# Fused cross-attention and FP4 feed-forward layer in raw Bass, with hand-placed semaphores, a two-tile software pipeline and a dynamic loop on every engine

A Trainium2 kernel in raw Bass, reviewed for correctness before it was run.

## The reference

~~~python
import numpy as np
import jax
import jax.numpy as jnp
def _softmax(x, axis=-1):
    return jax.nn.softmax(x, axis=axis)
def _gelu(x):
    return jax.nn.gelu(x, approximate=True)
def _silu(x):
    return jax.nn.silu(x)
def _sigmoid(x):
    return jax.nn.sigmoid(x)
def _layernorm(x, axis=-1, eps=1e-05):
    m = jnp.mean(x, axis=axis, keepdims=True)
    v = jnp.var(x, axis=axis, keepdims=True)
    return (x - m) / jnp.sqrt(v + eps)
def _scatter_add(tgt, idx, src, axis=0):
    return tgt.at[idx].add(src)
def _segment_sum(src, seg, n):
    return jax.ops.segment_sum(src, seg, n)
kernel_name = 'mk_xattn_ffn_d1_seqx_r2_65e051'
def setup_inputs(seed: int=0):
    np.random.seed(seed)
    _w = jnp.asarray
    def _rec_inputs():
        import jax
        import jax.numpy as jnp
        _rk = jax.random.key(seed)
        x = -0.000125 + 0.9999 * jax.random.normal(jax.random.fold_in(_rk, 1), (32, 256, 512), jnp.float32)
        _lenS = 256 - jax.random.randint(jax.random.fold_in(_rk, 7), (32,), 0, max(1, 256 // 4) + 1, jnp.int32)
        _lenS2 = 256 - jax.random.randint(jax.random.fold_in(_rk, 8), (32,), 0, max(1, 256 // 4) + 1, jnp.int32)
        _ctx_1024P = jax.random.normal(jax.random.fold_in(_rk, 11), (32, 16, 512), jnp.float32)
        _ctx_1024c = jax.random.dirichlet(jax.random.fold_in(_rk, 511), 0.3 * jnp.ones((16,), jnp.float32), (32, 256))
        _ctx_1024t = jnp.einsum('bsk,bkd->bsd', _ctx_1024c, _ctx_1024P)
        _ctx_1024t = _ctx_1024t * jax.lax.rsqrt(jnp.mean(jnp.square(_ctx_1024t)) + 1e-12) * 0.953939
        ctx_1024 = -1.52775e-05 + 0.999936 * (_ctx_1024t + 0.3 * jax.random.normal(jax.random.fold_in(_rk, 611), (32, 256, 512), jnp.float32))
        return (x, ctx_1024)
    x, ctx_1024 = _rec_inputs()
    def _L0_xattn_setup():
        import jax, jax.numpy as jnp
        import numpy as np
        G = 8
        SCALE = 0.125
        RESID = 1.0
        EPS = 1e-05
        key = jax.random.key(seed)
        ks = jax.random.split(key, 9)
        B, C, D = (64, 256, 512)
        s = 0.02
        return {'inp_q': jax.random.normal(ks[0], (B, C, D), jnp.float32), 'inp_k': jax.random.normal(ks[1], (B, C, D), jnp.float32), 'inp_v': jax.random.normal(ks[2], (B, C, D), jnp.float32), 'Wt': jax.random.normal(ks[3], (C, C), jnp.float32) * s, 'Wp': jax.random.normal(ks[4], (C, C), jnp.float32) * s, 'Wg': jax.random.normal(ks[5], (C, C), jnp.float32) * s, 'Wz': jax.random.normal(ks[6], (G, C // G, C // G), jnp.float32) * s, 'gamma': jax.random.normal(ks[7], (C,), jnp.float32), 'beta': jax.random.normal(ks[8], (C,), jnp.float32)}
    _L0_xattn_all = _L0_xattn_setup()
    _L0_xattn_in = {k: v for k, v in _L0_xattn_all.items() if k in ('Wt', 'Wp', 'Wg', 'Wz', 'gamma', 'beta')}
    del _L0_xattn_all
    def _L0_ffn_setup():
        import jax, jax.numpy as jnp
        import numpy as np
        BLOCK = 16
        _GRID = jnp.array([0.0, 0.5, 1.0, 1.5, 2.0, 3.0, 4.0, 6.0], dtype=jnp.float32)
        _MID = jnp.array([0.25, 0.75, 1.25, 1.75, 2.5, 3.5, 5.0], dtype=jnp.float32)
        def fp4_quant_dequant(x):
            shape = x.shape
            xb = x.reshape(shape[:-1] + (shape[-1] // BLOCK, BLOCK))
            scale = jnp.max(jnp.abs(xb), axis=-1, keepdims=True) / 6.0
            scale = jnp.maximum(scale, jnp.float32(1e-12))
            xn = xb / scale
            idx = jnp.searchsorted(_MID, jnp.abs(xn))
            q = _GRID[idx] * jnp.sign(xn) * scale
            return q.reshape(shape)
        def fp4_linear(x, w):
            xq = fp4_quant_dequant(x)
            wq = fp4_quant_dequant(w)
            return jnp.einsum('bsk,nk->bsn', xq, wq)
        key = jax.random.key(seed)
        k1, k2, k3, k4 = jax.random.split(key, 4)
        H, I = (512, 1408)
        x = jax.random.normal(k1, (4, 2048, H), dtype=jnp.float32)
        w_gate = jax.random.normal(k2, (I, H), dtype=jnp.float32) * 0.02
        w_up = jax.random.normal(k3, (I, H), dtype=jnp.float32) * 0.02
        w_down = jax.random.normal(k4, (H, I), dtype=jnp.float32) * 0.02
        return {'x': x, 'w_gate': w_gate, 'w_up': w_up, 'w_down': w_down}
    _L0_ffn_all = _L0_ffn_setup()
    _L0_ffn_in = {k: v for k, v in _L0_ffn_all.items() if k in ('w_gate', 'w_up', 'w_down')}
    del _L0_ffn_all
    return {'x': x, 'ctx_1024': ctx_1024, 'L0_xattn_Wt': _L0_xattn_in['Wt'], 'L0_xattn_Wp': _L0_xattn_in['Wp'], 'L0_xattn_Wg': _L0_xattn_in['Wg'], 'L0_xattn_Wz': _L0_xattn_in['Wz'], 'L0_xattn_gamma': _L0_xattn_in['gamma'], 'L0_xattn_beta': _L0_xattn_in['beta'], 'L0_ffn_w_gate': _L0_ffn_in['w_gate'], 'L0_ffn_w_up': _L0_ffn_in['w_up'], 'L0_ffn_w_down': _L0_ffn_in['w_down']}
def reference(x, ctx_1024, L0_xattn_Wt, L0_xattn_Wp, L0_xattn_Wg, L0_xattn_Wz, L0_xattn_gamma, L0_xattn_beta, L0_ffn_w_gate, L0_ffn_w_up, L0_ffn_w_down):
    import jax
    import jax.numpy as jnp
    def _L0_xattn_ref(inp_q, inp_k, inp_v, Wt, Wp, Wg, Wz, gamma, beta):
        import jax, jax.numpy as jnp
        import numpy as np
        G = 8
        SCALE = 0.125
        RESID = 1.0
        EPS = 1e-05
        b, C, d = inp_v.shape
        cg = C // G
        t = jnp.einsum('oc,bcd->bod', Wt, inp_v)
        p = jnp.einsum('oc,bcd->bod', Wp, inp_q)
        g = jnp.einsum('oc,bcd->bod', Wg, inp_k)
        tg = t.reshape(b, G, cg, d)
        pg = p.reshape(b, G, cg, d)
        gg = g.reshape(b, G, cg, d)
        att = jnp.einsum('bgcd,bgcd->bg', pg, gg) * SCALE
        x = att[:, :, None, None] * tg
        x = jnp.einsum('goc,bgcd->bgod', Wz, x)
        mean = x.mean(axis=(2, 3), keepdims=True)
        var = x.var(axis=(2, 3), keepdims=True)
        xn = (x - mean) / jnp.sqrt(var + EPS)
        xn = xn.reshape(b, C, d) * gamma[None, :, None] + beta[None, :, None]
        return xn + inp_v * RESID
    def _L0_ffn_ref(x, w_gate, w_up, w_down):
        import jax, jax.numpy as jnp
        import numpy as np
        BLOCK = 16
        _GRID = jnp.array([0.0, 0.5, 1.0, 1.5, 2.0, 3.0, 4.0, 6.0], dtype=jnp.float32)
        _MID = jnp.array([0.25, 0.75, 1.25, 1.75, 2.5, 3.5, 5.0], dtype=jnp.float32)
        def fp4_quant_dequant(x):
            shape = x.shape
            xb = x.reshape(shape[:-1] + (shape[-1] // BLOCK, BLOCK))
            scale = jnp.max(jnp.abs(xb), axis=-1, keepdims=True) / 6.0
            scale = jnp.maximum(scale, jnp.float32(1e-12))
            xn = xb / scale
            idx = jnp.searchsorted(_MID, jnp.abs(xn))
            q = _GRID[idx] * jnp.sign(xn) * scale
            return q.reshape(shape)
        def fp4_linear(x, w):
            xq = fp4_quant_dequant(x)
            wq = fp4_quant_dequant(w)
            return jnp.einsum('bsk,nk->bsn', xq, wq)
        gate = fp4_linear(x, w_gate)
        y = fp4_linear(x, w_up)
        h = jax.nn.silu(gate) * y
        return fp4_linear(h, w_down)
    x = x + _L0_xattn_ref(_layernorm(x, axis=-1), ctx_1024, ctx_1024, L0_xattn_Wt, L0_xattn_Wp, L0_xattn_Wg, L0_xattn_Wz, L0_xattn_gamma, L0_xattn_beta)
    x = x + _L0_ffn_ref(_layernorm(x, axis=-1), L0_ffn_w_gate, L0_ffn_w_up, L0_ffn_w_down)
    return x
_drawn_inputs = setup_inputs
def setup_inputs(seed=0):
    import zlib
    import numpy as np
    out = dict(_drawn_inputs(seed))
    spreads = {}
    factors = {}
    for name, (base, spread) in spreads.items():
        noise = np.random.default_rng([zlib.crc32(name.encode()), seed]).standard_normal(out[name].shape)
        drawn = base * np.exp(spread * noise) if base else spread * noise
        out[name] = jnp.asarray(drawn.astype(out[name].dtype))
    for name, factor in factors.items():
        out[name] = (out[name] * factor).astype(out[name].dtype)
    return out
~~~

## The kernel

A first version; none has passed the check yet.

The kernel runs the whole layer for 32 batches as 64 tiles of 128 channels, with each tile's attention computed two tiles ahead of its feed-forward. `Wz` and `Wt` are folded into one matrix, and the group norm is rebuilt from row statistics averaged by a block-diagonal matmul. FP4 rounding uses an exponent mask and a magic-number add, and the quantised operands are split into fp16 high and low halves so that three fp16 matmuls replace an fp32 one. Weights are quantised, transposed and kept in SBUF before the main loop starts.

~~~python
from contextlib import ExitStack
import concourse.bass as bass
from concourse import mybir
P = 128
F32 = mybir.dt.float32
F16 = mybir.dt.float16
U32 = mybir.dt.uint32
ALU = mybir.AluOpType
ACT = mybir.ActivationFunctionType
AX_X = mybir.AxisListType.X
RMAX = bass.bass_isa.ReduceOp.max
BLK = 16
EPS = 1e-5
SCALE = 0.125
SIXTH = 1.0 / 6.0
TINY = 1e-12
EXPONENT = 0x7F800000
SNAP = 1.5 * 2.0 ** 22
SNAP_BELOW = 1.0 - 2.0 ** -22
XS = 2.0 ** 8
QS = 2.0 ** 10
def at_least(eng, sem, n):
    if isinstance(n, int) and n <= 0:
        return
    eng.wait_ge(sem, n)
def wait_apart(eng, always, sem, n):
    eng.wait_ge(always, 1)
    eng.wait_ge(sem, n)
def build(nc, x, ctx_in, Wt, Wp, Wg, Wz, gamma, beta, w_gate, w_up, w_down, out):
    NB, C, D = x.shape
    H = w_gate.shape[0]
    G = Wz.shape[0]
    CG = C // G
    HT = C // P
    NT = NB * HT
    KD = D // P
    KH = H // P
    GROUPS = 4
    GW = H // GROUPS
    XB, HB = D // BLK, H // BLK
    SETS = [(0, 4), (4, 4), (8, 3)]
    assert HT == 2 and KD == 4 and KH == 11 and GW <= 512 and GW % BLK == 0 and CG == 32
    WCOLS = KD * H
    WCH = WCOLS // H
    with ExitStack() as stack:
        def sb(name, shape, dt=F32):
            return stack.enter_context(nc.sbuf_tensor(name, shape, dt))
        def psum(name, shape, dt=F32):
            return stack.enter_context(nc.psum_tensor(name, shape, dt))
        def sem(name):
            return stack.enter_context(nc.semaphore(name))
        pairs = psum("pairs", [P, 2, 2, 512])
        tbank = psum("tbank", [P, 2, 4, P])
        obank = psum("obank", [P, D])
        ubank = psum("ubank", [P, D])
        ident = sb("ident", [P, P])
        gmean = sb("gmean", [P, P])
        minus_half = sb("minus_half", [P, 2])
        eps_col = sb("eps_col", [P, 2])
        snap_minus = sb("snap_minus", [P, 1])
        gb = sb("gb", [P, 2, HT])
        w_nat = sb("w_nat", [P, 3, HT, C])
        wz_bd = sb("wz_bd", [P, HT, P])
        wzT = sb("wzT", [P, HT, P])
        wpT = sb("wpT", [P, HT, C])
        wgT = sb("wgT", [P, HT, C])
        wuT = sb("wuT", [P, HT, C])
        w1 = [[sb(f"w_{n}_{part}", [P, KD, H], F16) for part in ("hi", "lo")] for n in ("gate", "up")]
        w2 = [sb(f"w_down_{part}", [P, KH, D], F16) for part in ("hi", "lo")]
        raw = [sb(f"raw{n}", [P, WCOLS]) for n in range(2)]
        w_amax = sb("w_amax", [P, WCOLS // BLK])
        w_scale = [sb(f"w_scale{n}", [P, WCOLS // BLK]) for n in range(2)]
        w_rinv = [sb(f"w_rinv{n}", [P, WCOLS // BLK]) for n in range(2)]
        w_max = sb("w_max", [P, 3, 2])
        w_pow = sb("w_pow", [P, 3, 2])
        w_unit = sb("w_unit", [P, 3])
        x_in = sb("x_in", [P, HT, D])
        c_in = sb("c_in", [P, HT, D])
        xc = sb("xc", [P, HT, D])
        q = sb("q", [P, HT, D])
        ln1_st = sb("ln1_st", [P, HT, 6])
        ln1_mv = sb("ln1_mv", [P, HT, 2])
        ln1_rs = sb("ln1_rs", [P, HT, 2])
        p_sb = sb("p_sb", [P, D])
        u_sb = sb("u_sb", [P, D])
        u_st = sb("u_st", [P, 6])
        rowst = sb("rowst", [P, 3])
        grp = sb("grp", [P, 3])
        att = sb("att", [P, 12])
        ln2_st = sb("ln2_st", [P, 6])
        ln2_mv = sb("ln2_mv", [P, 2])
        ln2_rs = sb("ln2_rs", [P, 2])
        v_sb = sb("v_sb", [P, D])
        x1 = sb("x1", [P, 4, D])
        xn = sb("xn", [P, D])
        xm = sb("xm", [P, D])
        xq = sb("xq", [P, D])
        x_amax = sb("x_amax", [P, XB])
        x_scale = sb("x_scale", [P, XB])
        x_rinv = sb("x_rinv", [P, XB])
        xT = [[sb(f"xT{s}_{part}", [P, KD, P], F16) for part in ("hi", "lo")] for s in range(2)]
        silu = sb("silu", [P, 2, GW])
        h = sb("h", [P, H])
        hm = sb("hm", [P, H])
        hq = sb("hq", [P, H])
        h_amax = sb("h_amax", [P, HB])
        h_scale = sb("h_scale", [P, HB])
        h_rinv = sb("h_rinv", [P, HB])
        h_unit = sb("h_unit", [P, HB])
        h_row = sb("h_row", [P, 2])
        h_pow = sb("h_pow", [P, 2])
        o_unit = sb("o_unit", [P, 2])
        hT_parts = sb("hT_parts", [P, 2, KH, P], F16)
        hT = [hT_parts[:, part] for part in range(2)]
        o_sb = sb("o_sb", [P, 2, D])
        wy = (h[:, :], hq[:, :])
        wm = (hm[:, :], hT_parts[:].rearrange("p a k n -> p (a k n)").bitcast(F32))
        consts_made = sem("consts_made")
        ident_made = sem("ident_made")
        diag_zeroed = sem("diag_zeroed")
        vectors_loaded = sem("vectors_loaded")
        attw_loaded = sem("attw_loaded")
        diag_loaded = sem("diag_loaded")
        raw_loaded = [sem(f"raw_loaded{m}") for m in range(3)]
        attw_in_psum = sem("attw_in_psum")
        attw_copied = sem("attw_copied")
        w_amax_done = sem("w_amax_done")
        w_rowmax_done = sem("w_rowmax_done")
        w_allmax_done = sem("w_allmax_done")
        w_scale_done = sem("w_scale_done")
        w_rinv_done = sem("w_rinv_done")
        w_small = sem("w_small")
        w_unit_done = sem("w_unit_done")
        w_y_done = sem("w_y_done")
        w_exp_done = sem("w_exp_done")
        w_snap_done = sem("w_snap_done")
        w_t_done = sem("w_t_done")
        w_r_done = sem("w_r_done")
        w_q_done = sem("w_q_done")
        w_turned = sem("w_turned")
        w_hi_done = sem("w_hi_done")
        w_lo_done = sem("w_lo_done")
        x_loaded = sem("x_loaded")
        c_loaded = sem("c_loaded")
        ln1_stats = sem("ln1_stats")
        ln1_mean = sem("ln1_mean")
        ln1_eps = sem("ln1_eps")
        ln1_rstd = sem("ln1_rstd")
        q_ready = sem("q_ready")
        xc_ready = sem("xc_ready")
        p_done = sem("p_done")
        g_done = sem("g_done")
        u_done = sem("u_done")
        p_copied = sem("p_copied")
        u_copied = sem("u_copied")
        pg_summed = sem("pg_summed")
        u_stats = sem("u_stats")
        rowst_ready = sem("rowst_ready")
        grp_done = sem("grp_done")
        grp_copied = sem("grp_copied")
        sq_steps = sem("sq_steps")
        spread_done = sem("spread_done")
        w_ready = sem("w_ready")
        aff_steps = sem("aff_steps")
        v_ready = sem("v_ready")
        x1_ready = sem("x1_ready")
        ln2_stats = sem("ln2_stats")
        ln2_mean = sem("ln2_mean")
        ln2_eps = sem("ln2_eps")
        ln2_rstd = sem("ln2_rstd")
        xn_ready = sem("xn_ready")
        x_amax_done = sem("x_amax_done")
        x_scale_done = sem("x_scale_done")
        x_rinv_done = sem("x_rinv_done")
        x_y_done = sem("x_y_done")
        x_exp_done = sem("x_exp_done")
        x_snap_done = sem("x_snap_done")
        x_t_done = sem("x_t_done")
        x_r_done = sem("x_r_done")
        xq_ready = sem("xq_ready")
        x_turned = sem("x_turned")
        x_hi_done = sem("x_hi_done")
        x_lo_done = sem("x_lo_done")
        gu_done = sem("gu_done")
        silu_done = sem("silu_done")
        h_done = sem("h_done")
        h_amax_done = sem("h_amax_done")
        h_row_done = sem("h_row_done")
        h_rowscale_done = sem("h_rowscale_done")
        h_pow_done = sem("h_pow_done")
        h_inv_done = sem("h_inv_done")
        h_scale_done = sem("h_scale_done")
        h_rinv_done = sem("h_rinv_done")
        h_unit_done = sem("h_unit_done")
        o_unit_done = sem("o_unit_done")
        h_y_done = sem("h_y_done")
        h_exp_done = sem("h_exp_done")
        h_snap_done = sem("h_snap_done")
        h_t_done = sem("h_t_done")
        h_r_done = sem("h_r_done")
        hq_ready = sem("hq_ready")
        h_turned = sem("h_turned")
        h_hi_done = sem("h_hi_done")
        h_lo_done = sem("h_lo_done")
        o_done = sem("o_done")
        o_ready = sem("o_ready")
        o_written = [sem(f"o_written{s}") for s in range(2)]
        x_dram = x.rearrange("b (h p) d -> b p h d", p=P)
        c_dram = ctx_in.rearrange("b (h p) d -> b p h d", p=P)
        o_dram = out.rearrange("b (h p) d -> (b h) p d", p=P)
        raw_dram = [w_gate.rearrange("(r p) k -> p r k", p=P), w_up.rearrange("(r p) k -> p r k", p=P),
                    w_down.rearrange("(r p) k -> p r k", p=P)]
        def blocks(ap):
            return ap.rearrange("p (b e) -> p b e", e=BLK)
        def over_block(ap):
            n = ap.shape[1]
            return ap.unsqueeze(2).to_broadcast([P, n, BLK])
        weight_sets = []
        for m in range(3):
            if m < 2:
                for r in range(KH):
                    cols = [r * D + k * P for k in range(KD)]
                    weight_sets.append((m, cols, (cols[-1] + P - 1) // H,
                                        [w1[m][part][:, :, r * P:(r + 1) * P] for part in range(2)]))
            else:
                for r in range(KD):
                    for k0, nk in SETS:
                        cols = [r * H + (k0 + k) * P for k in range(nk)]
                        weight_sets.append((m, cols, r,
                                            [w2[part][:, k0:k0 + nk, r * P:(r + 1) * P] for part in range(2)]))
        sets_of_matrix = [sum(1 for s in weight_sets if s[0] <= m) for m in range(3)]
        block = stack.enter_context(nc.Block())
        @block.sync
        def _(sp):
            def load_x(b):
                at_least(sp, q_ready, HT * b)
                at_least(sp, xc_ready, HT * b)
                sp.dma_start(x_in[:], x_dram[b]).then_inc(x_loaded, 16)
            def load_ctx(b):
                at_least(sp, u_done, HT * b)
                at_least(sp, xc_ready, HT * b)
                sp.dma_start(c_in[:], c_dram[b]).then_inc(c_loaded, 16)
            def store(j, s):
                sp.wait_ge(o_ready, j + 1)
                sp.dma_start(o_dram[j], o_sb[:, s, :]).then_inc(o_written[s], 16)
            load_x(0)
            load_ctx(0)
            for n, w in enumerate((Wt, Wp, Wg)):
                sp.dma_start(w_nat[:, n], w.rearrange("(h p) c -> p h c", p=P)).then_inc(attw_loaded, 16)
            with nc.allow_non_contiguous_dma("512 numbers"):
                for n, w in enumerate((gamma, beta)):
                    sp.dma_start(gb[:, n, :], w.rearrange("(h p) -> p h", p=P)).then_inc(vectors_loaded, 16)
            sp.wait_ge(diag_zeroed, 1)
            for g in range(G):
                r = (g % (P // CG)) * CG
                sp.dma_start(wz_bd[r:r + CG, g // (P // CG), r:r + CG], Wz[g]).then_inc(diag_loaded, 16)
            for m in range(2):
                sp.dma_start(raw[m][:].rearrange("p (r k) -> p r k", k=D), raw_dram[m]).then_inc(raw_loaded[m], 16)
            load_x(1)
            load_ctx(1)
            sp.wait_ge(w_turned, sets_of_matrix[0])
            sp.dma_start(raw[0][:].rearrange("p (r k) -> p r k", k=H), raw_dram[2]).then_inc(raw_loaded[2], 16)
            def body(i):
                ahead = not isinstance(i, int) or i + 2 < NB
                for s in range(HT):
                    j = HT * i + s
                    if ahead and s == 0:
                        load_x(i + 2)
                    if ahead and s == 1:
                        load_ctx(i + 2)
                    if not isinstance(j, int) or j > 0:
                        store(j - 1, 1 - s)
            body(0)
            with sp.Fori(1, NB - 2) as i:
                body(i)
            body(NB - 2)
            body(NB - 1)
            store(NT - 1, 1)
            for s in range(2):
                sp.wait_ge(o_written[s], 16 * (NT // 2))
        @block.tensor
        def _(pe):
            def scores(t, s):
                pe.wait_ge(q_ready, (t - s) + HT)
                for n, (wT, src, done) in enumerate(((wpT, q, p_done), (wgT, c_in, g_done), (wuT, c_in, u_done))):
                    if n == 1:
                        pe.wait_ge(c_loaded, (t - s) * (16 // HT) + 16)
                    if n == 2:
                        at_least(pe, u_copied, t)
                        at_least(pe, w_ready, t)
                    dst = ubank[:, :] if n == 2 else pairs[:, s, n, :]
                    for k in range(HT):
                        mm = pe.matmul(dst, wT[:, k, s * P:(s + 1) * P], src[:, k, :], start=(k == 0), stop=(k == HT - 1))
                    mm.then_inc(done, 1)
            def group_means(t):
                pe.wait_ge(u_copied, t + 1)
                pe.wait_ge(pg_summed, t + 1)
                pe.wait_ge(rowst_ready, t + 1)
                pe.matmul(ubank[:, 0:3], gmean[:, :], rowst[:, :], start=True, stop=True).then_inc(grp_done, 1)
            def group_spread(t):
                pe.wait_ge(sq_steps, 2 * t + 2)
                pe.wait_ge(grp_copied, t + 1)
                pe.matmul(ubank[:, 4:5], gmean[:, :], att[:, 1:2], start=True, stop=True).then_inc(spread_done, 1)
            def turn_x(t):
                pe.wait_ge(xq_ready, t + 1)
                for k in range(KD):
                    mm = pe.transpose(tbank[:, 0, k, :], xq[:, k * P:(k + 1) * P], ident[:, :])
                mm.then_inc(x_turned, 1)
            def turn_h(j, r):
                pe.wait_ge(hq_ready, 3 * j + r + 1)
                k0, nk = SETS[r]
                for k in range(nk):
                    mm = pe.transpose(tbank[:, (r + 1) % 2, k, :], hq[:, (k0 + k) * P:(k0 + k + 1) * P], ident[:, :])
                mm.then_inc(h_turned, 1)
            def hidden(j, s, c):
                pair = (s + 1 + c) % 2
                for k in range(KD):
                    for part, wpart in ((0, 0), (0, 1), (1, 0)):
                        for n in range(2):
                            mm = pe.matmul(pairs[:, pair, n, 0:GW], xT[s][part][:, k, :],
                                           w1[n][wpart][:, k, c * GW:(c + 1) * GW],
                                           start=(k == 0 and part == 0 and wpart == 0), stop=(k == KD - 1 and part == 1))
                mm.then_inc(gu_done, 1)
            def output(j):
                at_least(pe, o_ready, j)
                for r, (k0, nk) in enumerate(SETS):
                    pe.wait_ge(h_lo_done, 3 * j + r + 1)
                    for k in range(k0, k0 + nk):
                        for part, wpart in ((0, 0), (0, 1), (1, 0)):
                            mm = pe.matmul(obank[:, :], hT[part][:, k, :], w2[wpart][:, k, :],
                                           start=(k == 0 and part == 0 and wpart == 0), stop=(k == KH - 1 and part == 1))
                mm.then_inc(o_done, 1)
            pe.wait_ge(ident_made, 2)
            pe.wait_ge(attw_loaded, 48)
            for n in range(2):
                for k in range(HT):
                    for s in range(HT):
                        mm = pe.transpose(tbank[:, n, k * HT + s, :], w_nat[:, 1 + n, s, k * P:(k + 1) * P], ident[:, :])
                mm.then_inc(attw_in_psum, 1)
            pe.wait_ge(diag_loaded, 16 * G)
            for s in range(HT):
                mm = pe.transpose(obank[:, s * P:(s + 1) * P], wz_bd[:, s, :], ident[:, :])
            mm.then_inc(attw_in_psum, 1)
            pe.wait_ge(attw_copied, 3)
            for k in range(HT):
                for s in range(HT):
                    mm = pe.matmul(tbank[:, 0, k * HT + s, :], w_nat[:, 0, s, k * P:(k + 1) * P], wzT[:, s, :],
                                   start=True, stop=True)
            mm.then_inc(attw_in_psum, 1)
            pe.wait_ge(attw_copied, 4)
            pe.wait_ge(consts_made, 1)
            for t in range(HT):
                scores(t, t)
                group_means(t)
                group_spread(t)
            turn_x(0)
            pe.wait_ge(x_lo_done, 1)
            for n, (m, cols, chunk, _) in enumerate(weight_sets):
                pe.wait_ge(w_q_done, WCH * m + chunk + 1)
                at_least(pe, w_lo_done, n - 1)
                for k, col in enumerate(cols):
                    mm = pe.transpose(tbank[:, n % 2, k, :], raw[m % 2][:, col:col + P], ident[:, :])
                mm.then_inc(w_turned, 1)
            pe.wait_ge(w_lo_done, len(weight_sets))
            def body(i):
                more = not isinstance(i, int) or i + 1 < NB
                for s in range(HT):
                    j = HT * i + s
                    first = isinstance(j, int) and j == 0
                    if more:
                        at_least(pe, h_done, GROUPS * (j - 1) + 3)
                        scores(j + 2, s)
                    pe.wait_ge(x_lo_done, j + 1)
                    for c in range(GROUPS):
                        if c == 1 and more:
                            pe.wait_ge(pg_summed, j + 3)
                        else:
                            at_least(pe, h_done, GROUPS * j + (c - 1 if c else 0))
                        hidden(j, s, c)
                        if c == 0 and (more or s == 0):
                            at_least(pe, h_lo_done, 3 * (j - 2) + 2)
                            turn_x(j + 1)
                        if c > 0 and not first:
                            if c == 2 and (more or s == 0):
                                pe.wait_ge(x_lo_done, j + 2)
                            elif c != 2:
                                at_least(pe, h_lo_done, 3 * (j - 1) + (c - 2 if c == 3 else 0))
                            turn_h(j - 1, c - 1)
                        if c == 1 and more:
                            group_means(j + 2)
                        if c == 2 and more:
                            group_spread(j + 2)
                    if not first:
                        output(j - 1)
            body(0)
            with pe.Fori(1, NB - 2) as i:
                body(i)
            body(NB - 2)
            body(NB - 1)
            for r in range(3):
                pe.wait_ge(h_lo_done, 3 * (NT - 1) + max(r - 1, 0))
                turn_h(NT - 1, r)
            output(NT - 1)
        @block.scalar
        def _(act):
            def copy_scores(t, s):
                act.wait_ge(p_done, t + 1)
                at_least(act, pg_summed, t)
                nc.scalar.copy(p_sb[:, :], pairs[:, s, 0, :]).then_inc(p_copied, 1)
                act.wait_ge(u_done, t + 1)
                at_least(act, u_stats, t)
                at_least(act, v_ready, t)
                nc.scalar.copy(u_sb[:, :], ubank[:, :]).then_inc(u_copied, 1)
            def affine(t):
                act.wait_ge(aff_steps, 8 * t + 8)
                at_least(act, x1_ready, t)
                nc.scalar.activation(v_sb[:, :], u_sb[:, :], ACT.Identity, bias=att[:, 10:11],
                                     scale=att[:, 8:9]).then_inc(v_ready, 1)
            def split_hi(dst, bank, n, turned, count, done):
                act.wait_ge(turned, count)
                nc.scalar.copy(dst, tbank[:, bank, 0:n, :]).then_inc(done, 1)
            def snap(buf, exp_done, count, done):
                act.wait_ge(exp_done, count)
                nc.scalar.activation(buf, buf, ACT.Relu, bias=snap_minus[:, :], scale=SNAP).then_inc(done, 1)
            for n, (dst, src) in enumerate(((wpT[:, :, :], tbank[:, 0]), (wgT[:, :, :], tbank[:, 1]),
                                            (wzT[:, :, :], obank[:, 0:HT * P]), (wuT[:, :, :], tbank[:, 0]))):
                act.wait_ge(attw_in_psum, n + 1)
                nc.scalar.copy(dst.rearrange("p a b -> p (a b)"),
                               src if n == 2 else src.rearrange("p a b -> p (a b)")).then_inc(attw_copied, 1)
            act.wait_ge(consts_made, 1)
            for t in range(HT):
                copy_scores(t, t)
                affine(t)
                snap(xm[:, :], x_exp_done, t + 1, x_snap_done)
            split_hi(xT[0][0][:, :, :], 0, KD, x_turned, 1, x_hi_done)
            for n in range(3 * WCH + 2):
                if n < 3 * WCH:
                    snap(wm[n % 2], w_exp_done, n + 1, w_snap_done)
                for k, (m, cols, chunk, dst) in enumerate(weight_sets):
                    if WCH * m + chunk == n - 2:
                        split_hi(dst[0], k % 2, len(cols), w_turned, k + 1, w_hi_done)
            def body(i):
                more = not isinstance(i, int) or i + 1 < NB
                for s in range(HT):
                    j = HT * i + s
                    first = isinstance(j, int) and j == 0
                    if more:
                        copy_scores(j + 2, s)
                    for c in range(GROUPS):
                        act.wait_ge(gu_done, GROUPS * j + c + 1)
                        at_least(act, h_done, GROUPS * j + c - 1)
                        nc.scalar.activation(silu[:, c % 2, :], pairs[:, (s + 1 + c) % 2, 0, 0:GW], ACT.Silu,
                                             scale=w_unit[:, 0:1]).then_inc(silu_done, 1)
                        if c == 0 and (more or s == 0):
                            split_hi(xT[1 - s][0][:, :, :], 0, KD, x_turned, j + 2, x_hi_done)
                        if c > 0 and not first:
                            k0, nk = SETS[c - 1]
                            split_hi(hT[0][:, k0:k0 + nk, :], c % 2, nk, h_turned, 3 * (j - 1) + c, h_hi_done)
                        if c == 2 and more:
                            affine(j + 2)
                    snap(hm[:, :], h_exp_done, j + 1, h_snap_done)
                    if more:
                        snap(xm[:, :], x_exp_done, j + 3, x_snap_done)
            body(0)
            with act.Fori(1, NB - 2) as i:
                body(i)
            body(NB - 2)
            body(NB - 1)
            for r, (k0, nk) in enumerate(SETS):
                split_hi(hT[0][:, k0:k0 + nk, :], (r + 1) % 2, nk, h_turned, 3 * (NT - 1) + r + 1, h_hi_done)
        @block.vector
        def _(dve):
            def to_y(y, src, rinv, done):
                nc.vector.scalar_tensor_tensor(out=blocks(y), in0=blocks(src), scalar=SNAP_BELOW, in1=over_block(rinv),
                                               op0=ALU.mult, op1=ALU.mult).then_inc(done, 1)
            def power(m, y, done):
                nc.vector.tensor_scalar(m.bitcast(U32), y.bitcast(U32), EXPONENT, None, ALU.bitwise_and).then_inc(done, 1)
            def snap_add(y, m, done):
                nc.vector.scalar_tensor_tensor(out=y, in0=m, scalar=SNAP, in1=y, op0=ALU.add, op1=ALU.add).then_inc(done, 1)
            def snap_back(y, m, done):
                nc.vector.scalar_tensor_tensor(out=y, in0=m, scalar=SNAP, in1=y, op0=ALU.add,
                                               op1=ALU.subtract).then_inc(done, 1)
            def to_q(q_out, y, scale, factor, done):
                nc.vector.scalar_tensor_tensor(out=blocks(q_out), in0=blocks(y), scalar=-factor, in1=over_block(scale),
                                               op0=ALU.mult, op1=ALU.mult).then_inc(done, 1)
            def block_max(dst, src, done):
                nc.vector.tensor_reduce(dst, blocks(src), AX_X, ALU.max, apply_absolute_value=True).then_inc(done, 1)
            def fp4_scale(dst, amax, done):
                nc.vector.tensor_scalar(dst, amax, SIXTH, TINY, ALU.mult, ALU.max).then_inc(done, 1)
            def split_lo(dst, hi, bank, n, hi_done, count, done):
                dve.wait_ge(hi_done, count)
                nc.vector.tensor_tensor(dst, tbank[:, bank, 0:n, :], hi, ALU.subtract).then_inc(done, 1)
            def ln1(b):
                dve.wait_ge(x_loaded, 16 * b + 16)
                for s in range(HT):
                    nc.vector.bn_stats(ln1_st[:, s, :], x_in[:, s, :]).then_inc(ln1_stats, 16 // HT)
                for s in range(HT):
                    wait_apart(dve, vectors_loaded, ln1_stats, 16 * b + 16)
                    nc.vector.bn_aggr(ln1_mv[:, s, :], ln1_st[:, s, :]).then_inc(ln1_mean, 1)
            def normalise1(b):
                dve.wait_ge(ln1_rstd, b + 1)
                at_least(dve, p_done, HT * b)
                for s in range(HT):
                    nc.vector.tensor_scalar(q[:, s, :], x_in[:, s, :], ln1_mv[:, s, 0:1], ln1_rs[:, s, 1:2],
                                            ALU.subtract, ALU.mult).then_inc(q_ready, 1)
            def row_stats(t, s):
                at_least(dve, grp_done, t)
                at_least(dve, sq_steps, 2 * t)
                dve.wait_ge(p_copied, t + 1)
                dve.wait_ge(g_done, t + 1)
                nc.vector.scalar_tensor_tensor(out=p_sb[:, :], in0=pairs[:, s, 1, :], scalar=1.0, in1=p_sb[:, :],
                                               op0=ALU.mult, op1=ALU.mult, accum_out=rowst[:, 0:1]).then_inc(pg_summed, 1)
                dve.wait_ge(u_copied, t + 1)
                nc.vector.bn_stats(u_st[:, :], u_sb[:, :]).then_inc(u_stats, 1)
                wait_apart(dve, vectors_loaded, u_stats, t + 1)
                nc.vector.bn_aggr(rowst[:, 1:3], u_st[:, :]).then_inc(rowst_ready, 1)
            def copy_group(t):
                dve.wait_ge(grp_done, t + 1)
                at_least(dve, aff_steps, 8 * t)
                nc.vector.tensor_copy(grp[:, :], ubank[:, 0:3]).then_inc(grp_copied, 1)
            def variance(t):
                dve.wait_ge(spread_done, t + 1)
                dve.wait_ge(aff_steps, 8 * t + 2)
                nc.vector.scalar_tensor_tensor(out=att[:, 11:12], in0=ubank[:, 4:5], scalar=grp[:, 2:3], in1=att[:, 3:4],
                                               op0=ALU.add, op1=ALU.mult).then_inc(w_ready, 1)
            def residual(t, s):
                dve.wait_ge(v_ready, t + 1)
                dve.wait_ge(xc_ready, t + 1)
                at_least(dve, o_ready, t - 3)
                nc.vector.tensor_tensor(x1[:, t % 4, :], v_sb[:, :], xc[:, s, :], ALU.add).then_inc(x1_ready, 1)
                wait_apart(dve, vectors_loaded, x1_ready, t + 1)
                nc.vector.bn_stats(ln2_st[:, :], x1[:, t % 4, :]).then_inc(ln2_stats, 1)
                wait_apart(dve, vectors_loaded, ln2_stats, t + 1)
                nc.vector.bn_aggr(ln2_mv[:, :], ln2_st[:, :]).then_inc(ln2_mean, 1)
            def normalise2(t):
                dve.wait_ge(ln2_rstd, t + 1)
                at_least(dve, xq_ready, t)
                nc.vector.tensor_scalar(xn[:, :], x1[:, t % 4, :], ln2_mv[:, 0:1], ln2_rs[:, 1:2],
                                        ALU.subtract, ALU.mult).then_inc(xn_ready, 1)
            def x_first(t):
                dve.wait_ge(xn_ready, t + 1)
                block_max(x_amax[:, :], xn[:, :], x_amax_done)
            def x_scales(t):
                dve.wait_ge(x_amax_done, t + 1)
                fp4_scale(x_scale[:, :], x_amax[:, :], x_scale_done)
                dve.wait_ge(x_scale_done, t + 1)
                nc.vector.reciprocal(x_rinv[:, :], x_scale[:, :]).then_inc(x_rinv_done, 1)
            def x_y(t):
                dve.wait_ge(x_rinv_done, t + 1)
                to_y(xn[:, :], xn[:, :], x_rinv[:, :], x_y_done)
            def x_power(t):
                dve.wait_ge(x_y_done, t + 1)
                power(xm[:, :], xn[:, :], x_exp_done)
            def x_finish(t):
                dve.wait_ge(x_snap_done, t + 1)
                snap_add(xn[:, :], xm[:, :], x_t_done)
                dve.wait_ge(x_t_done, t + 1)
                snap_back(xn[:, :], xm[:, :], x_r_done)
                dve.wait_ge(x_r_done, t + 1)
                at_least(dve, x_turned, t)
                to_q(xq[:, :], xn[:, :], x_scale[:, :], XS, xq_ready)
            def h_first(j):
                dve.wait_ge(h_done, GROUPS * j + GROUPS)
                block_max(h_amax[:, :], h[:, :], h_amax_done)
            def h_scales(j, s):
                dve.wait_ge(h_amax_done, j + 1)
                fp4_scale(h_scale[:, :], h_amax[:, :], h_scale_done)
                nc.vector.tensor_reduce(h_row[:, 0:1], h_amax[:, :], AX_X, ALU.max).then_inc(h_row_done, 1)
                dve.wait_ge(h_scale_done, j + 1)
                nc.vector.reciprocal(h_rinv[:, :], h_scale[:, :]).then_inc(h_rinv_done, 1)
                dve.wait_ge(h_row_done, j + 1)
                fp4_scale(h_row[:, 1:2], h_row[:, 0:1], h_rowscale_done)
            def h_units(j, s):
                dve.wait_ge(h_rowscale_done, j + 1)
                power(h_pow[:, 0:1], h_row[:, 1:2], h_pow_done)
                dve.wait_ge(h_pow_done, j + 1)
                nc.vector.reciprocal(h_pow[:, 1:2], h_pow[:, 0:1]).then_inc(h_inv_done, 1)
                nc.vector.tensor_scalar(o_unit[:, s:s + 1], h_pow[:, 0:1], w_unit[:, 2:3], None,
                                        ALU.mult).then_inc(o_unit_done, 1)
                dve.wait_ge(h_inv_done, j + 1)
                nc.vector.tensor_scalar(h_unit[:, :], h_scale[:, :], h_pow[:, 1:2], QS, ALU.mult,
                                        ALU.mult).then_inc(h_unit_done, 1)
            def h_y(j):
                dve.wait_ge(h_rinv_done, j + 1)
                to_y(h[:, :], h[:, :], h_rinv[:, :], h_y_done)
            def h_power(j):
                dve.wait_ge(h_y_done, j + 1)
                power(hm[:, :], h[:, :], h_exp_done)
            def h_snap(j):
                dve.wait_ge(h_snap_done, j + 1)
                snap_add(h[:, :], hm[:, :], h_t_done)
                dve.wait_ge(h_t_done, j + 1)
                snap_back(h[:, :], hm[:, :], h_r_done)
            def h_finish(j):
                dve.wait_ge(h_r_done, j + 1)
                dve.wait_ge(h_unit_done, j + 1)
                for r, (k0, nk) in enumerate(SETS):
                    at_least(dve, h_turned, 3 * (j - 1) + r + 1)
                    a, b = k0 * P, (k0 + nk) * P
                    to_q(hq[:, a:b], h[:, a:b], h_unit[:, a // BLK:b // BLK], 1.0, hq_ready)
            def gated(j, s, c):
                dve.wait_ge(silu_done, GROUPS * j + c + 1)
                if c == 0:
                    at_least(dve, hq_ready, 3 * j)
                nc.vector.scalar_tensor_tensor(out=h[:, c * GW:(c + 1) * GW], in0=pairs[:, (s + 1 + c) % 2, 1, 0:GW],
                                               scalar=w_unit[:, 1:2], in1=silu[:, c % 2, :], op0=ALU.mult,
                                               op1=ALU.mult).then_inc(h_done, 1)
            def emit(j, s, written):
                dve.wait_ge(o_done, j + 1)
                dve.wait_ge(o_unit_done, j + 1)
                at_least(dve, o_written[s], written)
                nc.vector.scalar_tensor_tensor(out=o_sb[:, s, :], in0=obank[:, :], scalar=o_unit[:, s:s + 1],
                                               in1=x1[:, (j + 4) % 4, :], op0=ALU.mult, op1=ALU.add).then_inc(o_ready, 1)
            dve.wait_ge(vectors_loaded, 32)
            ln1(0)
            normalise1(0)
            for t in range(HT):
                row_stats(t, t)
                copy_group(t)
                variance(t)
                residual(t, t)
                normalise2(t)
                x_first(t)
                x_scales(t)
                x_y(t)
                x_power(t)
                x_finish(t)
            split_lo(xT[0][1][:, :, :], xT[0][0][:, :, :], 0, KD, x_hi_done, 1, x_lo_done)
            ln1(1)
            normalise1(1)
            def weight_scales(m):
                dve.wait_ge(raw_loaded[m], 16)
                for n in range(WCH):
                    block_max(w_amax[:, n * HB:(n + 1) * HB], raw[m % 2][:, n * H:(n + 1) * H], w_amax_done)
                dve.wait_ge(w_amax_done, WCH * m + WCH)
                fp4_scale(w_scale[m % 2][:, :], w_amax[:, :], w_scale_done)
                dve.wait_ge(w_scale_done, m + 1)
                nc.vector.tensor_reduce(w_max[:, m, 0:1], w_scale[m % 2][:, :], AX_X, ALU.max).then_inc(w_rowmax_done, 1)
                nc.vector.reciprocal(w_rinv[m % 2][:, :], w_scale[m % 2][:, :]).then_inc(w_rinv_done, 1)
                dve.wait_ge(w_allmax_done, m + 1)
                power(w_pow[:, m, 0:1], w_max[:, m, 1:2], w_small)
                dve.wait_ge(w_small, 3 * m + 1)
                nc.vector.reciprocal(w_pow[:, m, 1:2], w_pow[:, m, 0:1]).then_inc(w_small, 1)
                nc.vector.tensor_scalar(w_unit[:, m:m + 1], w_pow[:, m, 0:1], 1.0 / (QS * (QS if m == 2 else XS)), None,
                                        ALU.mult).then_inc(w_unit_done, 1)
                dve.wait_ge(w_small, 3 * m + 2)
                nc.vector.tensor_scalar(w_scale[m % 2][:, :], w_scale[m % 2][:, :], w_pow[:, m, 1:2], QS, ALU.mult,
                                        ALU.mult).then_inc(w_small, 1)
                dve.wait_ge(w_rinv_done, m + 1)
                dve.wait_ge(w_small, 3 * m + 3)
            def weight_finish(n):
                m, c = divmod(n, WCH)
                y, mm = wy[n % 2], wm[n % 2]
                dve.wait_ge(w_snap_done, n + 1)
                snap_add(y, mm, w_t_done)
                dve.wait_ge(w_t_done, n + 1)
                snap_back(y, mm, w_r_done)
                dve.wait_ge(w_r_done, n + 1)
                to_q(raw[m % 2][:, c * H:(c + 1) * H], y, w_scale[m % 2][:, c * HB:(c + 1) * HB], 1.0, w_q_done)
            weight_scales(0)
            for n in range(3 * WCH + 2):
                m, c = divmod(n, WCH)
                if n < 3 * WCH:
                    at_least(dve, w_q_done, n - 1)
                    to_y(wy[n % 2], raw[m % 2][:, c * H:(c + 1) * H], w_rinv[m % 2][:, c * HB:(c + 1) * HB], w_y_done)
                    dve.wait_ge(w_y_done, n + 1)
                    power(wm[n % 2], wy[n % 2], w_exp_done)
                if 1 <= n <= 3 * WCH:
                    weight_finish(n - 1)
                for k, (sm, cols, chunk, dst) in enumerate(weight_sets):
                    if WCH * sm + chunk == n - 2:
                        split_lo(dst[1], dst[0], k % 2, len(cols), w_hi_done, k + 1, w_lo_done)
                if n % WCH == WCH - 1 and m < 2:
                    weight_scales(m + 1)
            def body(i):
                more = not isinstance(i, int) or i + 1 < NB
                ahead = not isinstance(i, int) or i + 2 < NB
                for s in range(HT):
                    j = HT * i + s
                    t = j + 2
                    first = isinstance(j, int) and j == 0
                    if not first:
                        h_snap(j - 1)
                    if more:
                        row_stats(t, s)
                    if not first:
                        h_finish(j - 1)
                    for c in range(GROUPS):
                        gated(j, s, c)
                        if c == 0 and (more or s == 0):
                            split_lo(xT[1 - s][1][:, :, :], xT[1 - s][0][:, :, :], 0, KD, x_hi_done, j + 2, x_lo_done)
                        if c > 0 and not first:
                            k0, nk = SETS[c - 1]
                            split_lo(hT[1][:, k0:k0 + nk, :], hT[0][:, k0:k0 + nk, :], c % 2, nk, h_hi_done,
                                     3 * (j - 1) + c, h_lo_done)
                        if c == 0 and ahead and s == 0:
                            ln1(i + 2)
                        if c == 1 and more:
                            copy_group(t)
                        if c == 1 and ahead and s == 1:
                            normalise1(i + 2)
                        if c == 2 and more:
                            variance(t)
                            residual(t, s)
                    h_first(j)
                    if more:
                        normalise2(t)
                    h_scales(j, s)
                    if more:
                        x_first(t)
                    h_y(j)
                    if more:
                        x_scales(t)
                    h_units(j, s)
                    if more:
                        x_y(t)
                    h_power(j)
                    if more:
                        x_power(t)
                    if not first:
                        emit(j - 1, 1 - s, 16 * (i - 1) if s == 0 else 16 * i)
                    if more:
                        x_finish(t)
            body(0)
            with dve.Fori(1, NB - 2) as i:
                body(i)
            body(NB - 2)
            body(NB - 1)
            h_snap(NT - 1)
            h_finish(NT - 1)
            for r, (k0, nk) in enumerate(SETS):
                split_lo(hT[1][:, k0:k0 + nk, :], hT[0][:, k0:k0 + nk, :], (r + 1) % 2, nk, h_hi_done,
                         3 * (NT - 1) + r + 1, h_lo_done)
            emit(NT - 1, 1, 16 * (NB - 1))
        @block.gpsimd
        def _(pool):
            nc.gpsimd.memset(wz_bd[:], 0.0).then_inc(diag_zeroed, 1)
            nc.gpsimd.memset(ident[:], 0.0).then_inc(ident_made, 1)
            pool.wait_ge(ident_made, 1)
            nc.gpsimd.affine_select(out=ident[:], in_=ident[:], compare_op=ALU.not_equal, fill=1.0, base=0,
                                    pattern=[[-1, P]], channel_multiplier=1).then_inc(ident_made, 1)
            nc.gpsimd.memset(minus_half[:], -0.5).then_inc(ident_made, 1)
            nc.gpsimd.memset(snap_minus[:], -SNAP).then_inc(ident_made, 1)
            nc.gpsimd.memset(eps_col[:], EPS).then_inc(ident_made, 1)
            nc.gpsimd.memset(gmean[:], 0.0).then_inc(ident_made, 1)
            pool.wait_ge(ident_made, 6)
            for g in range(P // CG):
                a, b = g * CG, (g + 1) * CG
                made = nc.gpsimd.memset(gmean[a:b, a:b], 1.0 / CG)
            made.then_inc(consts_made, 1)
            pool.wait_ge(consts_made, 1)
            pool.wait_ge(vectors_loaded, 32)
            def inverse_root(dst, var_eps, n, count, eps_done, done):
                pool.wait_ge(eps_done, count)
                nc.gpsimd.tensor_tensor(dst, var_eps, minus_half[:, 0:n], ALU.pow).then_inc(done, 1)
            def ln1(b):
                pool.wait_ge(ln1_mean, HT * b + HT)
                nc.gpsimd.tensor_tensor(ln1_rs[:, :, 0], ln1_mv[:, :, 1], eps_col[:, :], ALU.add).then_inc(ln1_eps, 1)
                at_least(pool, q_ready, HT * b)
                inverse_root(ln1_rs[:, :, 1], ln1_rs[:, :, 0], HT, b + 1, ln1_eps, ln1_rstd)
            def add_ctx(b):
                pool.wait_ge(x_loaded, 16 * b + 16)
                pool.wait_ge(c_loaded, 16 * b + 16)
                at_least(pool, x1_ready, HT * b)
                for s in range(HT):
                    nc.gpsimd.tensor_tensor(xc[:, s, :], x_in[:, s, :], c_in[:, s, :], ALU.add).then_inc(xc_ready, 1)
            def columns(t, s):
                pool.wait_ge(grp_copied, t + 1)
                at_least(pool, w_ready, t)
                at_least(pool, v_ready, t)
                nc.gpsimd.tensor_tensor(att[:, 0:1], rowst[:, 1:2], grp[:, 1:2], ALU.subtract).then_inc(sq_steps, 1)
                nc.gpsimd.tensor_scalar(att[:, 2:3], grp[:, 0:1], SCALE * CG, None, ALU.mult).then_inc(aff_steps, 1)
                pool.wait_ge(sq_steps, 2 * t + 1)
                nc.gpsimd.tensor_tensor(att[:, 1:2], att[:, 0:1], att[:, 0:1], ALU.mult).then_inc(sq_steps, 1)
                pool.wait_ge(aff_steps, 8 * t + 1)
                nc.gpsimd.tensor_tensor(att[:, 3:4], att[:, 2:3], att[:, 2:3], ALU.mult).then_inc(aff_steps, 1)
                nc.gpsimd.tensor_tensor(att[:, 4:5], att[:, 2:3], gb[:, 0, s:s + 1], ALU.mult).then_inc(aff_steps, 1)
                pool.wait_ge(w_ready, t + 1)
                nc.gpsimd.tensor_tensor(att[:, 5:6], att[:, 11:12], eps_col[:, 0:1], ALU.add).then_inc(aff_steps, 1)
                pool.wait_ge(aff_steps, 8 * t + 4)
                nc.gpsimd.tensor_tensor(att[:, 6:7], att[:, 5:6], minus_half[:, 0:1], ALU.pow).then_inc(aff_steps, 1)
                pool.wait_ge(aff_steps, 8 * t + 5)
                nc.gpsimd.tensor_tensor(att[:, 8:9], att[:, 4:5], att[:, 6:7], ALU.mult).then_inc(aff_steps, 1)
                pool.wait_ge(aff_steps, 8 * t + 6)
                nc.gpsimd.tensor_tensor(att[:, 9:10], grp[:, 1:2], att[:, 8:9], ALU.mult).then_inc(aff_steps, 1)
                pool.wait_ge(aff_steps, 8 * t + 7)
                nc.gpsimd.tensor_tensor(att[:, 10:11], gb[:, 1, s:s + 1], att[:, 9:10], ALU.subtract).then_inc(aff_steps, 1)
                pool.wait_ge(ln2_mean, t + 1)
                nc.gpsimd.tensor_tensor(ln2_rs[:, 0:1], ln2_mv[:, 1:2], eps_col[:, 0:1], ALU.add).then_inc(ln2_eps, 1)
                inverse_root(ln2_rs[:, 1:2], ln2_rs[:, 0:1], 1, t + 1, ln2_eps, ln2_rstd)
            ln1(0)
            add_ctx(0)
            for t in range(HT):
                columns(t, t)
            ln1(1)
            add_ctx(1)
            for m in range(3):
                pool.wait_ge(w_rowmax_done, m + 1)
                nc.gpsimd.partition_all_reduce(w_max[:, m, 1:2], w_max[:, m, 0:1], P, RMAX).then_inc(w_allmax_done, 1)
            def body(i):
                ahead = not isinstance(i, int) or i + 2 < NB
                for s in range(HT):
                    columns(HT * i + s + 2, s)
                    if ahead and s == 0:
                        ln1(i + 2)
                    if ahead and s == 1:
                        add_ctx(i + 2)
            body(0)
            with pool.Fori(1, NB - 2) as i:
                body(i)
            body(NB - 2)
_INS = ["x", "ctx_1024", "L0_xattn_Wt", "L0_xattn_Wp", "L0_xattn_Wg", "L0_xattn_Wz", "L0_xattn_gamma",
        "L0_xattn_beta", "L0_ffn_w_gate", "L0_ffn_w_up", "L0_ffn_w_down"]
def kernel(**inputs):
    import numpy as _np
    import concourse.bacc as _bacc
    from concourse import mybir as _mybir
    from concourse.bass_utils import run_bass_kernel_spmd as _run
    nc = _bacc.Bacc("TRN2", target_bir_lowering=False, num_devices=1)
    arrays, args = {}, []
    for name in _INS:
        a = _np.ascontiguousarray(inputs[name])
        arrays[f"in_{name}"] = a
        args.append(nc.dram_tensor(f"in_{name}", a.shape, _mybir.dt.from_np(a.dtype), kind="ExternalInput").ap())
    out = nc.dram_tensor("out_0", arrays["in_x"].shape, _mybir.dt.float32, kind="ExternalOutput").ap()
    build(nc, *args, out)
    r = _run(nc, [arrays], core_ids=[0])
    return r.results[0]["out_0"]
~~~

## The check

The check is the build for the chip, then a run in the instruction-level simulator with its race detector on. The run must end, and the outputs must be finite and agree with the reference within bounds. The ways it can end:

A. it passes
B. a data race: two accesses to the same memory (SBUF, PSUM or DRAM) that nothing orders, a PSUM bank conflict among them
C. a semaphore race: a wait that different increments can meet, or an increment or clear that is not ordered with a wait and can change what the wait sees
D. deadlock or hang: instructions wait on each other for ever, whether the build finds the cycle, the simulator stops, or the run times out
E. NaN or inf turns up in an output or on the way
F. wrong values: finite, but they differ from the reference by more than the check allows
G. a read of memory that was never written or still holds another tile's data, or an access out of bounds
H. the build refuses the kernel: no space, an operand or instruction that the hardware rules do not allow, or a check of the builder such as low-precision accumulation
I. the chip stops the program with an error

## The review, before the run

**Space.** The SBUF tensors sum to about 207.6 KB per partition. The Trainium skill's SBUF page leaves about 208 KiB (212,992 B) after descriptor scratch, so they fit with roughly 5 KB spare. PSUM is `pairs` 4 banks, `tbank` 2, `obank` 1 and `ubank` 1, exactly 8. About 93 semaphores are used.

**`pairs`.** `scores(j+2, s)` writes pair s. Its last user was chunk 2 of tile j-1, covered by `at_least(pe, h_done, GROUPS * (j - 1) + 3)`. Chunk 0 writes pair 1-s after `h_done` reaches 4j. Chunk 1 reuses pair s after `pg_summed` reaches j+3, which implies `p_copied`. Chunks 2 and 3 wait for 4j+1 and 4j+2. Gate and up lie in separate banks, so their interleaved groups do not clear each other's bits.

**`tbank`.** Bank 0 alternates between `turn_x(j+1)` and `turn_h(j-1,1)`; bank 1 takes r=0 and r=2. The waits 3(j-2)+2, 3(j-1), `x_lo_done` j+2 and 3(j-1)+1 each name the previous reader. Tile 63 omits the chunk-2 wait, but chunk 1 already required 186, which covers tile 61. The low half waits for the high half, so ACT and DVE never read a bank together.

**`ubank`.** The order is scores, ACT copy, means, DVE copy, spread, variance, each step waited for. Scores also wait for `w_ready` t.

**`obank`, `o_sb`.** `output(j)` waits for `o_ready` j. `emit` passes 16(i-1) for slot 1 and 16i for slot 0, matching the earlier stores in each slot. The final waits are 512 for 32 stores per slot.

**`x1`.** Tiles j-1 to j+2 are live in four slots; `o_ready` t-3 frees the slot of t-4.

**Inputs.** `load_x` waits for `q_ready` and `xc_ready`; `load_ctx` waits for `u_done` and `xc_ready`. At most one load is in flight on each of those semaphores.

**Small columns.** `aff_steps` gets exactly 8 increments and `sq_steps` 2 per tile. `columns` waits for `w_ready` and `v_ready` t before overwriting `att`. `ln1_stats` gets 8+8 against 16b+16. The `wait_ge(always, 1)` in `wait_apart` comes after DVE has waited for 32 on `vectors_loaded`, so it is already met.

**Weights.** There are 11+11+12 sets. `raw[0]` is reloaded after `w_turned` 11. DVE drains the chunk-3 sets at n=5, before `weight_scales(2)` at n=7, so there is no cycle. `w_scale[0]` is free after n=4. `wy` and `wm` alias `h`, `hq`, `hm` and `hT_parts`; PE's wait for `w_lo_done` 34 separates the two uses.

**Deadlock.** In one trip, `row_stats` and `h_finish` precede `gated`. `affine` follows the chunk-2 high split that DVE needs before `variance`. `emit(j-1)` needs only chunks whose `h_done` has been issued. SP's order of load and store closes no cycle. The loop covers 1..29 and bodies 30 and 31 are unrolled; Pool stops after 30, having produced tiles 62 and 63.

**Numerics.** SNAP·max(p,1) gives steps of 0.5, 1 and 2 by binade, and `SNAP_BELOW` sends ties downward, as `searchsorted` does. The `snap_back` sign is undone by `-factor`. Quantised weights and h stay below 12·1024, and x below about 22.6·256, inside fp16. Only lo·lo is dropped. Last-bit differences can flip isolated FP4 codes. The folded group norm keeps att² against eps correctly.

**Least trust.** The builder-facing forms deserve it: the integer mask `EXPONENT`, the fp16-to-fp32 `bitcast` of `hT_parts`, `pow` on GpSimd, the increment of 8 on a compute instruction, and `t % 4` in a dynamic address. The skill overview speaks of compute increments of 1. None of these is contradicted by the code, but none can be closed from it either. Next comes the reading of `accum_out` as a sum.

Chances: A 0.57, B 0.07, C 0.04, D 0.04, E 0.02, F 0.09, G 0.02, H 0.14, I 0.01.
Forecast: A

## The result

The version passed the check.

## Why

The check passed. Nothing in the code read against it opens a fault. No earlier try or partial run is shown, so each slip named below is not run.

**`pairs`.** Pair `s` passes from chunk 2 of tile j-1 to the scores of tile j+2, then to chunk 1 of tile j. `at_least(pe, h_done, GROUPS * (j - 1) + 3)` guards the first handover and `pe.wait_ge(pg_summed, j + 3)` the second. `pg_summed` comes from the DVE instruction that reads both `pairs[:, s, 1, :]` and the copied `p_sb`, so the ACT read is over too. A count one lower on the second wait could let a matmul write a bank still being read. On the first it could do so at tile 1; from tile 2 on, the `h_lo_done` wait in `output(j - 2)` also follows chunk 2 of tile j-1 on DVE.

**`tbank` bank 0.** `turn_x(j + 1)` fills it at chunk 0 and `turn_h(j - 1, 1)` refills it at chunk 2, after `pe.wait_ge(x_lo_done, j + 2)`. That count follows the DVE read, which itself waited for the ACT read. Without it the transposes could overwrite x that is still being split.

**`hT_parts` and `xT`.** The wait inside `split_hi` does not name their last reader: it is for `h_turned` or `x_turned`. That suffices because PE issues `output(j-2)` before `turn_h(j-1, ...)`, and `hidden(j-1, ...)` before `turn_x(j+1)`; the Trainium skill's page "TensorE: Matmul & The Clock Gate" says matmuls finish in program order. Earlier waits cover the same readers: in tile j, ACT has waited for `gu_done` to reach 4j+1 before it splits x, and DVE's `emit(j - 2)` has waited for `o_done` before the `h_finish(j - 1)` that `turn_h(j - 1, ...)` needs. Moving `output(j - 1)` past the next tile's `turn_h` calls would therefore hang: those calls wait for `h_finish(j)`, which DVE reaches only after `emit(j - 1)` has seen that output's `o_done`.

**`w_unit`.** `w_unit_done` is incremented but never waited for. ACT's read of `w_unit[:, 0:1]` is ordered through `gu_done`. PE starts the main loop after `pe.wait_ge(w_lo_done, len(weight_sets))`, and the last `split_lo` follows every `w_unit` write on DVE.

**`o_unit` and `x1`.** `h_units(j, s)` runs before `emit(j - 1, 1 - s, ...)`, so `o_unit` needs its two columns. With one column, tile j-1 would be scaled by tile j's unit. When `residual(j + 2, s)` writes, tiles j-1 to j+2 are live, so `t % 4` is the minimum. With three slots, a wait for `emit(j-1)` would sit earlier on DVE than that emit and never end.

**Weights.** The 34 sets have chunk counts 2, 3, 3, 3 for gate and up, and 3 per chunk for down. `w_turned` reaches 11 once the gate's chunk-3 sets are turned. DVE splits these at n=5, before `weight_scales(2)` waits for the reloaded `raw[0]` at the end of n=7. Had DVE reached that wait before those splits, PE would have stalled on `w_lo_done` and the reload would never start.

**Numerics.** `Relu(SNAP*p - SNAP)` followed by `+ SNAP` gives SNAP·max(p,1), whose spacing is 0.5, 1 and 2 for p up to 1, 2 and 4. `SNAP_BELOW` moves ties down, as `searchsorted` does. The sign reversed by `snap_back` is restored by `scalar=-factor`. Dividing by a power of two near the largest scale keeps weights and h below 12·1024. Without it, large h values could overflow fp16.

**Operand forms.** The pass shows that the build and simulator accept the increment of `16 // HT` on `bn_stats`, `ALU.pow` on GpSimd, the integer mask, the bitcast and the dynamic `t % 4`. It agrees with `accum_out` being a row sum.

The result does not give the error's margin to its bounds, how many FP4 codes flipped, or the run time. It also does not say which waits are redundant.

## On a chip

The skill overview says compute semaphores increment by 1, and `ln1_stats` takes 8 per `bn_stats`; the simulator accepted this and no chip run is shown. The ScalarE page describes activations as table fits with per-function error budgets, so if the simulator's `Silu` is more exact than the table, more FP4 codes of h could flip on a chip.

## The review in hindsight

The forecast was right. What decided it was taking each PSUM bank to its previous reader and matching the count, as in "The waits 3(j-2)+2, 3(j-1), `x_lo_done` j+2 and 3(j-1)+1 each name the previous reader", and following `raw[0]` through the set counts to rule out a cycle. The SBUF total, the `o_written` counts and the 512 in the final waits recompute to the same values.

There is a real gap. `hT_parts` is covered only for the change from weight preparation to the main loop, and `xT` and `silu` are not mentioned, though all three are reused within the main loop. The waits inside the splits do not name the last readers of `hT_parts` and `xT`, so these needed an argument from PE program order or from the earlier `o_done` and `gu_done` waits. The unused `w_unit_done` also went unnoticed, and with it the indirect ordering of `w_unit`. All of these close safely, so the forecast does not change.

The operand forms were left open and given 0.14 under H, which was fair: the code alone could not settle them, and the result did.

## What to carry to other kernels

In a hand-synchronised pipeline, list for every reused buffer the last reader and the wait that covers it; where the wait beside the write does not name that reader, write down the chain of earlier waits and program order that covers it, because reordering one call could break it or close a cycle. Count live tiles at the moment of the write, including work that trails by a tile, before accepting a slot count. Check each semaphore that is incremented but never waited for, and find what orders its data instead. For values split into fp16 halves, bound the scaled magnitude as well as the precision.
